# A change to a kernel

A Trainium2 kernel in raw Bass. Each change is traced through the code before it is run; then its result is given, and at the end why.

## The inputs

From the reference program:

~~~python
kernel_name = 'mk_cond_seq_d1_seqx_r2_440f1b'
~~~

The reference program's inputs, by name, type and shape:

~~~text
x: float32 [8, 512, 576]
cond_1152: float32 [8, 576]
L0_cond_qkv_w: float32 [576, 1728]
L0_cond_qkv_b: float32 [1728]
L0_cond_out_w: float32 [576, 576]
L0_cond_out_b: float32 [576]
L0_cond_w1: float32 [576, 2304]
L0_cond_b1: float32 [2304]
L0_cond_w2: float32 [2304, 576]
L0_cond_b2: float32 [576]
L0_cond_ada_w: float32 [576, 3456]
L0_cond_ada_b: float32 [3456]
~~~

## The kernel

This version passes the check below. Parts that the changes do not touch are left out, as marked.

~~~python
import concourse.bass as bass
from concourse import mybir
F32 = mybir.dt.float32
F32R = mybir.dt.float32r
ACT = mybir.ActivationFunctionType
ALU = mybir.AluOpType
AX_X = mybir.AxisListType.X
B, T, D = 8, 512, 576
H, HD = 16, 36
E = 4 * D
P = 128
EPS = 1e-6
NT = T // P
NK = 5
TAIL = D - 4 * P
DP = NK * P
NQ = 4
HQ = H // NQ
NC = 2 * D // P
QW = HQ * HD
UN = 2 * H
VW = 2 * HD + 1
MW = HD + 2
HALF = D // 2
NJ = E // P
YA = 256
YB = D - YA
T_BANK = (1, 0, 1, 0, 0)
# ... lines 29 to 31 left out
def v_count(uses, half, t):
    place = half * NT + t
    if uses.jobs is PROLOGUE:
        return place
    return uses.b * 2 * NT + place + (0 if place >= NT + 2 else 2 * NT)
def p_batch(uses, c):
    if uses.jobs is PROLOGUE:
        return 0
    return uses.b if c == NC - 1 else uses.b + 1
# ... lines 41 to 43 left out
    def __init__(self, nc, base):
        self.nc, self.at = nc, base
    def tile(self, name, shape, dtype=F32):
        n = 4
        for s in shape[1:]:
            n *= s
        t = self.nc.alloc_sbuf_tensor_at(name, shape, dtype, offset=self.at)
        self.at += (n + 31) // 32 * 32
        return t
def f32(ap):
# ... lines 54 to 73 stand in the diff
def in_order(jobs):
    return [j for k in list(range(UN)) + ["flush"] for j in jobs[k]]
PROLOGUE = ([("T", k) for k in range(NK)] + [("P", c) for c in range(NC - 1)]
# ... lines 77 to 83 stand in the diff
        self.first, self.jobs, self.b = first, jobs, b
    def full(self, job):
        return self.first + self.jobs.index(job) + 1
    def before(self, job):
# ... lines 88 to 101 stand in the diff
    base = (nc.sbuf_base + 63) // 64 * 64
    lay = Layout(nc, base)
    sem = nc.alloc_semaphore
    mods = nc.dram_tensor("mods", [6, B, D], F32, kind="Internal").ap()
    qk_scr = nc.dram_tensor("qk_scr", [B, 2, 2 * D, T], F32, kind="Internal").ap()
    x1 = nc.dram_tensor("x1", [B, T, D], F32, kind="Internal").ap()
    bias_o = nc.dram_tensor("bias_o", [D], F32, kind="Internal").ap()
    ident = lay.tile("ident", [P, P])
    stats = lay.tile("stats", [P, NT, 2, 6])
    moments = lay.tile("moments", [P, NT, 2])
# ... lines 112 to 116 left out
    merge_f = lay.tile("merge_f", [VW, MW])
    merge = lay.tile("merge", [VW, MW], F32R)
    bqk_sb = lay.tile("bqk_sb", [P, NC])
    rowmax = lay.tile("rowmax", [P, NT, H])
    rden = lay.tile("rden", [P, 4, NT, 1])
    negmax = lay.tile("negmax", [HQ, 2, T], F32R)
    wqk_hi = lay.tile("wqk_hi", [P, NK, 2 * D], F32R)
    wqk_lo = lay.tile("wqk_lo", [P, NK - 1, 2 * D], F32R)
    wv_hi = lay.tile("wv_hi", [P, NK, D], F32R)
    wv_lo = lay.tile("wv_lo", [P, NK - 1, D], F32R)
    wo_hi = lay.tile("wo_hi", [P, NK, D], F32R)
# ... lines 128 to 134 stand in the diff
    resid_tmp = lay.tile("resid_tmp", [P, D])
    c2_sb = lay.tile("c2_sb", [P, D])
    m2_sb = lay.tile("m2_sb", [P, D])
    pv_hi = lay.tile("pv_hi", [VW, 2, T], F32R)
    pv_at = lay.at
    pv_lo = lay.tile("pv_lo", [VW, 2, T], F32R)
    pv_end = lay.at
    lay.at = pv_at
    pv_f = lay.tile("pv_f", [VW, 2, T])
    assert lay.at == pv_end
    shared = lay.at
    qs = [lay.tile(f"qs{i}", [3 * HD + 2, HQ, T], F32R) for i in range(2)]
    ks = [lay.tile(f"ks{i}", [3 * HD + 2, HQ, T], F32R) for i in range(2)]
    v_sb = lay.tile("v_sb", [P, NT, H, VW], F32R)
    e_at = lay.at
    e_lo = lay.tile("e_lo", [P, 2, 2 * T], F32R)
    e_hi = lay.tile("e_hi", [P, 2, 2 * T], F32R)
    a_end = lay.at
    lay.at = e_at
    e_f = lay.tile("e_f", [P, 2, 2 * T])
    lay.at = e_at
    at_hi = lay.tile("at_hi", [P, 2, NK, P], F32R)
    at_lo = lay.tile("at_lo", [P, 2, NK, P], F32R)
    lay.at = shared
# ... lines 159 to 166 left out
    assert lay.at <= a_end <= nc.sbuf_usable_end, (lay.at, a_end)
    lay.at = phase_base
# ... lines 169 to 176 left out
    z_hi = lay.tile("z_hi", [P, NK, T], F32R)
    z_lo = lay.tile("z_lo", [P, NK, T], F32R)
    g_f = lay.tile("g_f", [P, 2, T])
    h_hi = lay.tile("h_hi", [P, 2, T], F32R)
    h_lo = lay.tile("h_lo", [P, 2, T], F32R)
# ... lines 182 to 185 left out
    lay.at = raw_at
    raw2 = [lay.tile(f"raw2_{i}", [P, RAW]) for i in range(3)]
    assert lay.at <= b_end <= nc.sbuf_usable_end, b_end
    mm = [nc.alloc_psum_tensor(f"mm{i}", [P, 512], F32) for i in range(2)]
    pv = [nc.alloc_psum_tensor(f"pv{i}", [P, 512], F32) for i in range(2)]
    sct = nc.alloc_psum_tensor("sct", [P, 2, 512], F32)
    scs = nc.alloc_psum_tensor("scs", [P, 2, 512], F32)
    y_pair = pv
    y_own = [sct[:, 0, :], sct[:, 1, :], scs[:, 0, :], scs[:, 1, :]]
    def at_psum(t, part):
        return scs[:, t % 2, :] if part == 0 else pv[t % 2][:, 0:P]
# ... lines 197 to 210 left out
    mm_full = sem("mm_full")
# ... lines 212 to 221 left out
    ytmp_done = sem("ytmp_done")
    yhi_done = sem("yhi_done")
    y_done = sem("y_done")
# ... lines 225 to 227 left out
    vhi_done = sem("vhi_done")
    v_done = sem("v_done")
    stack_in = [sem(f"stack_in{i}") for i in range(2)]
    scs_full = sem("scs_full")
    scs_free = sem("scs_free")
    neg_hi = sem("neg_hi")
    neg_done = sem("neg_done")
    rows_in = [sem(f"rows_in{i}") for i in range(2)]
    sct_full = sem("sct_full")
    sct_free = sem("sct_free")
# ... lines 238 to 246 stand in the diff
    at_hi_done = sem("at_hi_done")
    at_done = sem("at_done")
    yb_done = sem("yb_done")
    r_add = sem("r_add")
    x1_out = sem("x1_out")
    sp_steps = sem("sp_steps")
    a_over = sem("a_over")
    sems_b = {n: sem("b_" + n) for n in (
        "small w_hi w_lo mm_full xn_in xr_in modt_in m5_in chain var_done rstd_done c5_done"
        " scaled xhat_done ztmp_done zhi_done z_done g_done hhi_done h_done m2_done yo_done"
        " o_add out").split()}
    def gather_mod(eng, section, b, done):
        src = mods[section:section + 2, b, :]
        for n in range(2):
            eng.dma_start(modt[:, n, 0:4], src[n, 0:4 * P].rearrange("(k p) -> p k", p=P)).then_inc(done, 16)
        tail = src[:, 4 * P:D].rearrange("s (p o) -> p s o", o=1)
        eng.dma_start(modt[0:TAIL, :, 4:5], tail).then_inc(done, 16)
        eng.dma_start(modt[TAIL:P, :, 4:5], tail).then_inc(done, 16)
    def load_rows(eng, dst, src, done):
        eng.dma_start(dst[:, 0:4, :], src[0:4 * P, :].rearrange("(k p) n -> p k n", p=P)).then_inc(done, 16)
        eng.dma_start(dst[0:TAIL, 4, :], src[4 * P:D, :]).then_inc(done, 16)
        eng.dma_start(dst[TAIL:P, 4, :], src[4 * P:D, :]).then_inc(done, 16)
# ... lines 269 to 273 left out
    def _(sp):
        def write_chunk(b, c):
            sp.wait_ge(p_done, b * NC + c + 1)
            sp.dma_start(qk_scr[b, :, c * P:(c + 1) * P, :].rearrange("h p t -> p h t"),
                         f32(dense[:, c % 2, :, :])).then_inc(dense_out[c % 2], 16)
        def load_stack(b, q, units=None):
            for c in CHUNKS[q] if q == 0 else (CHUNKS[q][0] - 1,) + CHUNKS[q]:
                sp.wait_ge(dense_out[c % 2], slot_writes(b, c) + 16)
                sp.sem_inc(sp_steps, 1)
            if units is not None:
                sp.wait_ge(sct_full, units)
            par = q % 2
            for dst, first, parts in ((qs[par], 0, (0, 1, 0)), (ks[par], QW, (0, 0, 1))):
                at = 2 * QW * q + first
                for n, part in enumerate(parts):
                    sp.dma_start(f32(dst[n * HD:(n + 1) * HD, :, :]),
                                 qk_scr[b, part, at:at + QW, :].rearrange("(i r) t -> r i t", r=HD)
# ... lines 291 to 296 left out
        def load_x(b, done):
            for t in range(NT):
                sp.dma_start(xt[:, t, 0:D], x[b, t * P:(t + 1) * P, :]).then_inc(done, 16)
        for s in dense_out:
            sp.sem_inc(s, 16)
        sp.sem_inc(x1_out, 16)
# ... lines 303 to 323 left out
        for i, w in enumerate((wv, wo)):
# ... lines 325 to 329 left out
        for c in range(3):
            write_chunk(0, c)
# ... lines 332 to 338 left out
        for c in range(3, 5):
            write_chunk(0, c)
        load_stack(0, 1)
        for c in range(5, NC - 1):
            write_chunk(0, c)
        load_neg(1, 0)
        def body(b, has_next):
            if has_next:
                sp.wait_ge(x1_out, b * 64 + 16)
                load_x(b + 1, xn_in)
                sp.wait_ge(y_done, b * NK + NK)
                gather_mod(sp, 0, b + 1, modt_in)
            write_chunk(b, NC - 1)
            load_neg(b * NQ + 2, 1)
            load_stack(b, 2, b * UN + 8 + 1)
            if has_next:
                write_chunk(b + 1, 0)
                sp.wait_ge(mm_full, body_uses(b, has_next).full(("T", NK - 1)))
            sp.wait_ge(x1_out, b * 64 + 16)
            load_x(b, xr_in)
            sp.dma_start(m2_sb[:, :], mods[2, b].partition_broadcast(P)).then_inc(m2_in, 16)
            sp.dma_start(c2_sb[:, :], bias_o.partition_broadcast(P)).then_inc(m2_in, 16)
            if has_next:
                write_chunk(b + 1, 1)
            load_neg(b * NQ + 3, 2)
            load_stack(b, 3, b * UN + 16 + 1)
            if has_next:
                for c in (2, 3, 4):
                    write_chunk(b + 1, c)
            load_neg(b * NQ + 4, 3)
            if has_next:
                load_stack(b + 1, 0, b * UN + 24 + 1)
                write_chunk(b + 1, 5)
                load_neg(b * NQ + 5, 0)
                write_chunk(b + 1, 6)
                load_stack(b + 1, 1, b * UN + UN + 1)
                write_chunk(b + 1, 7)
            for t in range(NT):
                sp.wait_ge(r_add, b * NT + t + 2)
                sp.dma_start(x1[b, t * P:(t + 1) * P, :], xt[:, t, 0:D]).then_inc(x1_out, 16)
        with sp.Fori(0, B - 1) as b:
            body(b, True)
        body(B - 1, False)
        sp.wait_ge(x1_out, 64 * B + 16)
        s = sems_b
        sp.wait_ge(a_over, 4)
        sp.dma_start(b1_sb[:, :], b1).then_inc(s["small"], 16)
        for n in range(10):
# ... lines 387 to 389 left out
            slot, done = raw2[n % 3], s_rawk[n % 3]
            if n < 4:
                sp.dma_start(slot[:, :], w1[n * P:(n + 1) * P, :]).then_inc(done, 16)
            elif n == 4:
                sp.dma_start(slot[0:TAIL, :], w1[4 * P:D, :]).then_inc(done, 16)
                sp.dma_start(slot[TAIL:P, :], w1[4 * P:D, :]).then_inc(done, 16)
            else:
                j = 4 * (n - 5)
                m = min(4, NJ - j)
                sp.dma_start(slot[:, 0:m * D].rearrange("p (j n) -> p j n", n=D),
                             w2[j * P:(j + m) * P, :].rearrange("(j p) n -> p j n", p=P)).then_inc(done, 16)
# ... lines 401 to 419 left out
        sp.sem_inc(s["out"], 16)
# ... lines 421 to 425 left out
    def _(pool):
        def inverse_deviation(count, var_sem, done):
            pool.wait_ge(var_sem, NT * count)
            pool.tensor_tensor(rstd[:, :], moments[:, :, 1], eps_half[:, 0, :], ALU.add).then_inc(done, 1)
            pool.wait_ge(done, 2 * count - 1)
            pool.tensor_tensor(rstd[:, :], rstd[:, :], eps_half[:, 1, :], ALU.pow).then_inc(done, 1)
        for n, (m, v) in enumerate(((ident[:, :], 0.0), (nident[:, :], 0.0), (merge_f[:, :], 0.0),
# ... lines 433 to 436 left out
        for n, (m, fill) in enumerate(((ident, 1.0), (nident, -1.0))):
# ... lines 438 to 444 left out
        pool.affine_select(out=merge_f[:, :], in_=merge_f[:, :], compare_op=ALU.not_equal, fill=1.0,
                           base=-HD, pattern=[[-1, MW]], channel_multiplier=1).then_inc(s_const, 1)
# ... lines 447 to 451 left out
            pool.wait_ge(s_mod_out[i], 48)
        pool.wait_ge(s_bo_out, 16)
        for i in range(2):
            pool.wait_ge(s_const, 10 + i)
            pool.memset(f32(ks[i][96:3 * HD + 2, :, :]), 1.0).then_inc(s_const, 1)
        pool.wait_ge(s_const, 12)
        pool.memset(f32(v_sb[:, :, :, VW - 1:VW]), 1.0).then_inc(s_const, 1)
        pool.sem_inc(r_add, 1)
        def body(b, has_next):
            for h in range(H):
# ... lines 462 to 468 stand in the diff
                    pool.tensor_tensor(c2_sb[:, :], c2_sb[:, :], m2_sb[:, :], ALU.mult).then_inc(c2_done, 1)
                    pool.wait_ge(c2_done, b * (NT + 1) + 1)
                    pool.wait_ge(xr_in, b * 64 + 64)
                if H // 2 + 2 <= h < H // 2 + 2 + NT:
                    t = h - H // 2 - 2
                    pool.tensor_tensor(xt[:, t, 0:D], xt[:, t, 0:D], c2_sb[:, :], ALU.add).then_inc(c2_done, 1)
            for t in range(NT):
                if t == 0:
                    pool.wait_ge(c2_done, b * (NT + 1) + NT + 1)
                pool.wait_ge(yb_done, b * 2 * NT + 2 * t + 3)
# ... lines 479 to 483 left out
        pool.sem_inc(a_over, 1)
# ... lines 485 to 499 left out
    def _(act):
        def chunk_hi(b, c, uses):
            act.wait_ge(mm_full, uses.full(("P", c)))
            act.wait_ge(dense_out[c % 2], slot_writes(b, c))
            act.activation(dense[:, c % 2, 0, :], mm[uses.bank(("P", c))][:, :], ACT.Identity,
                           bias=bqk_sb[:, c:c + 1]).then_inc(p_hi, 1)
        def v_high(half, t, uses):
            act.wait_ge(mm_full, uses.full(("V", half, t)))
            hd = H // 2
            act.activation(v_sb[:, t, half * hd:(half + 1) * hd, 0:HD],
                           mm[uses.bank(("V", half, t))][:, 0:HALF].rearrange("p (h d) -> p h d", d=HD),
                           ACT.Copy).then_inc(vhi_done, 1)
        def modulate(b, k, uses):
# ... lines 513 to 524 stand in the diff
            act.wait_ge(s_rawk[n], 48)
            act.activation(dst[:, :, col:col + D], raw[2 + n % 2][:, :, :], ACT.Copy).then_inc(s_w_hi, 1)
        act.wait_ge(s_const, 9)
        act.activation(merge[:, :], merge_f[:, :], ACT.Copy).then_inc(s_const, 1)
        pro = Uses(0, PROLOGUE)
        for k in range(NK):
            modulate(0, k, pro)
        for c in range(NC - 1):
            chunk_hi(0, c, pro)
        for half, t in [(0, t) for t in range(NT)] + [(1, 0), (1, 1)]:
            v_high(half, t, pro)
# ... lines 536 to 547 stand in the diff
            for unit in range(UN):
                n = b * UN + unit
                act.wait_ge(sct_full, n + 2)
                act.wait_ge(pv_done, n + 1)
                act.activation(e_f[:, unit % 2, :].rearrange("p (k t) -> p k t", k=2), sct[:, :, :],
                               ACT.Exp, scale=SCALE).then_inc(sct_free, 1)
                act.wait_ge(sct_free, n + 2)
                act.activation(e_hi[:, unit % 2, :], e_f[:, unit % 2, :], ACT.Copy).then_inc(ehi_done, 1)
                for job in JOBS[has_next][unit]:
                    if job[0] == "P":
                        chunk_hi(p_batch(uses, job[1]), job[1], uses)
                    elif job[0] == "V":
                        v_high(job[1], job[2], uses)
# ... lines 561 to 567 stand in the diff
                        act.wait_ge(mm_full, uses.full(job))
# ... lines 569 to 575 stand in the diff
            for t in range(NT):
                if t == 2 and has_next:
                    v_high(1, 1, uses)
                for n, (lo, hi) in enumerate(((0, 4), (4, 5))):
                    act.wait_ge(x_full, b * 2 * NT + 2 * t + n + 1)
                    if t >= 2 and n == 0:
                        act.wait_ge(mm_full, uses.full(("Y", t - 2, 1)))
                    act.activation(at_hi[:, t % 2, lo:hi, :], at_psum(t, n).rearrange("p (k t) -> p k t", t=P),
                                   ACT.Copy).then_inc(at_hi_done, 1)
        with act.Fori(0, B - 1) as b:
# ... lines 586 to 588 left out
        act.sem_inc(a_over, 1)
        s = sems_b
        for n in range(10):
            act.wait_ge(s_rawk[n % 3], 48 + 16 * (n // 3 + 1) + (16 if n % 3 == 1 and n >= 4 else 0))
            if n < 5:
                dst, src = w1_hi[:, n, :], raw2[n % 3][:, :]
            else:
                j = 4 * (n - 5)
                m = min(4, NJ - j)
                dst, src = w2_hi[:, j:j + m, :], raw2[n % 3][:, 0:m * D].rearrange("p (j n) -> p j n", n=D)
            act.activation(dst, src, ACT.Copy).then_inc(s["w_hi"], 1)
        def modulate_b(b, k, full):
            act.wait_ge(s["mm_full"], full)
# ... lines 602 to 605 left out
            elif not (isinstance(b, int) and b == 0):
                act.wait_ge(s["h_done"], b * NJ + k - 1)
            act.activation(g_f[:, k % 2, :], mm[T_BANK[k]][:, :], ACT.Identity, bias=modt[:, 0, k:k + 1],
                           scale=modt[:, 1, k:k + 1]).then_inc(s["ztmp_done"], 1)
            act.wait_ge(s["ztmp_done"], b * NK + k + 1)
            act.activation(z_hi[:, k, :], g_f[:, k % 2, :], ACT.Copy).then_inc(s["zhi_done"], 1)
        def body_b(b, has_next):
            for j in range(NJ):
                act.wait_ge(s["mm_full"], b * (NK + NJ) + NK + j + 1)
                if j >= 2:
                    act.wait_ge(s["m2_done"], b * NJ + j - 1)
                act.activation(g_f[:, j % 2, :], mm[(j + 1) % 2][:, :], ACT.Gelu_apprx_tanh,
                               bias=b1_sb[:, j:j + 1]).then_inc(s["g_done"], 1)
                act.wait_ge(s["g_done"], b * NJ + j + 2)
                act.activation(h_hi[:, j % 2, :], g_f[:, j % 2, :], ACT.Copy).then_inc(s["hhi_done"], 1)
# ... lines 621 to 623 left out
        act.sem_inc(s["g_done"], 1)
# ... lines 625 to 631 left out
    def _(dve):
        def moments_of(b, tile_in, in_sem, ch, done, t):
            if t == 0:
                dve.wait_ge(in_sem, b * 64 + 64)
            dve.bn_stats(stats[:, t, 0, :], tile_in[:, t, 0:HALF]).then_inc(ch, 1)
            dve.bn_stats(stats[:, t, 1, :], tile_in[:, t, HALF:D]).then_inc(ch, 1)
            dve.wait_ge(ch, b * 3 * NT + 3 * t + 2)
            dve.sem_inc(ch, 1)
            dve.bn_aggr(moments[:, t, :], stats[:, t, :, :]).then_inc(done, 1)
        def normalise(b, tile, rs, sc, done, t):
            if t == 0:
                dve.wait_ge(rs, b * 2 + 2)
            dve.tensor_scalar(tile[:, t, 0:D], tile[:, t, 0:D], moments[:, t, 0:1], rstd[:, t:t + 1],
# ... lines 645 to 653 stand in the diff
            dve.scalar_tensor_tensor(dense[:, c % 2, 1, :], mm[bank][:, :], bqk_sb[:, c:c + 1],
                                     f32(dense[:, c % 2, 0, :]), ALU.add, ALU.subtract).then_inc(p_done, 1)
        def v_low(half, t, uses):
            dve.wait_ge(vhi_done, v_count(uses, half, t) + 1)
            heads = slice(half * H // 2, (half + 1) * H // 2)
            dve.tensor_tensor(v_sb[:, t, heads, HD:2 * HD],
                              mm[uses.bank(("V", half, t))][:, 0:HALF].rearrange("p (h d) -> p h d", d=HD),
                              f32(v_sb[:, t, heads, 0:HD]), ALU.subtract).then_inc(v_done, 1)
        def max_of(n, q, tile):
            dve.wait_ge(scs_full, n + 1)
            i, t = divmod(tile, NT)
            dve.tensor_reduce(rowmax[:, t, q * HQ + i:q * HQ + i + 1], scs[:, tile % 2, :], AX_X, ALU.max
                              ).then_inc(scs_free, 1)
        def neg_low(count, q, uses):
            bank = uses.bank(("M", q))
            dve.wait_ge(neg_hi, count)
            dve.tensor_tensor(negmax[:, 1, :], mm[bank][0:HQ, :], f32(negmax[:, 0, :]), ALU.subtract
                              ).then_inc(neg_done, 1)
        dve.sem_inc(yb_done, 1)
# ... lines 673 to 691 left out
        def weights_low(n):
# ... lines 693 to 695 left out
            dve.tensor_tensor(dst[:, :, col:col + D], r[:, 0:4, :], f32(hi[:, 0:4, col:col + D]), ALU.subtract
                              ).then_inc(s_w_lo, 1)
            dve.tensor_tensor(hi[TAIL:P, 4, col:col + D], r[TAIL:P, 4, :], f32(hi[TAIL:P, 4, col:col + D]),
                              ALU.subtract).then_inc(s_w_lo, 1)
        for s in range(2):
            mod_half(s, 0)
            mod_half(s, 1)
        weights_low(0)
        weights_low(1)
        pro = Uses(0, PROLOGUE)
        for s in range(2, 6):
            mod_half(s, 0)
            mod_half(s, 1)
# ... lines 709 to 716 stand in the diff
            cols = slice(half * HALF, (half + 1) * HALF)
            dve.wait_ge(s_bo_full, half + 1)
            dve.tensor_tensor(bo_row[:, cols], pv[half][0:1, 0:HALF], bo_row[:, cols], ALU.add).then_inc(s_bo_done, 1)
        for c in range(3, NC - 1):
            chunk_low(0, c, pro)
        for half, t in [(0, t) for t in range(NT)] + [(1, 0), (1, 1)]:
            if t == 0:
                dve.wait_ge(s_const, 13)
            v_low(half, t, pro)
# ... lines 726 to 735 stand in the diff
                              rden[:, h % 4, :, :].to_broadcast([P, NT, HD]), ALU.mult).then_inc(o_done, 1)
        def body(b, has_next):
            uses = body_uses(b, has_next)
            for unit in range(UN):
                q, u = divmod(unit, 8)
# ... lines 741 to 747 stand in the diff
                                  ALU.subtract).then_inc(elo_done, 1)
                for job in JOBS[has_next][unit]:
                    if job[0] == "P":
                        chunk_low(p_batch(uses, job[1]), job[1], uses)
# ... lines 752 to 774 stand in the diff
                v_low(1, 0, uses)
            def transposed_low(t):
                for n, (lo, hi) in enumerate(((0, 4), (4, 5))):
                    dve.wait_ge(at_hi_done, b * 2 * NT + 2 * t + n + 1)
                    dve.tensor_tensor(at_lo[:, t % 2, lo:hi, :], at_psum(t, n).rearrange("p (k t) -> p k t", t=P),
                                      f32(at_hi[:, t % 2, lo:hi, :]), ALU.subtract).then_inc(at_done, 1)
            def times_m2(t):
                for half in range(2):
                    bank = uses.bank(("Y", t, half))
                    cols = slice(half * HALF, (half + 1) * HALF)
                    dve.wait_ge(mm_full, uses.full(("Y", t, half)))
# ... lines 786 to 789 left out
                    dve.tensor_tensor(resid_tmp[:, cols], mm[bank][:, 0:HALF], m2_sb[:, cols], ALU.mult
# ... lines 791 to 803 left out
        dve.sem_inc(a_over, 1)
        s = sems_b
        dve.sem_inc(s["yo_done"], 1)
        dve.sem_inc(s["o_add"], 1)
        for n in range(10):
            dve.wait_ge(s["w_hi"], n + 1)
            r = raw2[n % 3]
            if n < 4:
                dve.tensor_tensor(w1_lo[:, n, :], r[:, :], f32(w1_hi[:, n, :]), ALU.subtract).then_inc(s["w_lo"], 1)
            elif n == 4:
                dve.tensor_tensor(w1_hi[TAIL:P, 4, :], r[TAIL:P, :], f32(w1_hi[TAIL:P, 4, :]),
                                  ALU.subtract).then_inc(s["w_lo"], 1)
            else:
                j = 4 * (n - 5)
                m = min(4, NJ - j)
                dve.tensor_tensor(w2_lo[:, j:j + m, :], r[:, 0:m * D].rearrange("p (j n) -> p j n", n=D),
                                  f32(w2_hi[:, j:j + m, :]), ALU.subtract).then_inc(s["w_lo"], 1)
        def norm_b(b, first):
            if first:
# ... lines 823 to 829 left out
        def hidden_low(b, j):
            dve.wait_ge(s["hhi_done"], b * NJ + j + 1)
            dve.tensor_tensor(h_lo[:, j % 2, :], g_f[:, j % 2, :], f32(h_hi[:, j % 2, :]), ALU.subtract
                              ).then_inc(s["h_done"], 1)
        def z_low(b, k):
            dve.wait_ge(s["zhi_done"], b * NK + k + 1)
            dve.tensor_tensor(z_lo[:, k, :], g_f[:, k % 2, :], f32(z_hi[:, k, :]), ALU.subtract
                              ).then_inc(s["z_done"], 1)
        def add_sums(b, t):
# ... lines 839 to 842 left out
            pair = y_pair[t // 2][:, YA * (t % 2):YA * (t % 2) + YA]
            dve.tensor_tensor(y_out[:, 0:YA], pair, m5_sb[:, 0:YA], ALU.mult).then_inc(s["yo_done"], 1)
# ... lines 845 to 870 left out
    def _(pe):
        def bank_free(uses, job):
            b, last = uses.b, uses.before(job)
            if last is None:
                if uses.jobs is not PROLOGUE:
                    pe.wait_ge(yb_done, b * 2 * NT + 1)
                return
            kind, n = last[0], last[1]
            prologue = uses.jobs is PROLOGUE
            if kind == "T":
                pe.wait_ge(ytmp_done, (0 if prologue else b + 1) * NK + n + 1)
            elif kind == "P":
                pe.wait_ge(p_done, p_batch(uses, n) * NC + n + 1)
            elif kind == "V":
# ... lines 885 to 892 stand in the diff
            for k in chunks:
                if before is not None:
                    before(k)
                terms = [(w_hi, y_h), (w_hi, y_l)] + ([(w_lo, y_h)] if k < NK - 1 else [])
                for n, (w, y) in enumerate(terms):
                    last = pe.matmul(acc, w(k), y(k), start=(k == 0 and n == 0), stop=(k == NK - 1 and n == 1))
            return last
        def project(b, c, uses, part=None):
            job = ("P", c)
            if part != 1:
                bank_free(uses, job)
                if c == 0:
                    pe.wait_ge(y_done, b * NK + NK)
            cols = slice(c * P, (c + 1) * P)
            last = split_product(mm[uses.bank(job)][:, :], lambda k: wqk_hi[:, k, cols],
                                 lambda k: wqk_lo[:, k, cols], lambda k: y_hi[:, k, :],
                                 lambda k: y_lo[:, k, :], (range(NK), range(2), range(2, NK))[
                                     0 if part is None else part + 1])
            if part != 0:
                last.then_inc(mm_full, 1)
        def project_v(half, t, uses):
            job = ("V", half, t)
            bank = uses.bank(job)
            bank_free(uses, job)
            cols = slice(half * HALF, (half + 1) * HALF)
            toks = slice(t * P, (t + 1) * P)
            acc = mm[bank][:, 0:HALF]
            n = 0
            for k in range(NK - 1):
                for lhs, rhs in ((y_hi, wv_hi), (y_hi, wv_lo), (y_lo, wv_hi)):
                    pe.matmul(acc, lhs[:, k, toks], rhs[:, k, cols], start=(n == 0), stop=False)
                    n += 1
            pe.matmul(acc, y_hi[:, 4, toks], wv_hi[:, 4, cols], start=False, stop=False)
            pe.matmul(acc, y_lo[:, 4, toks], wv_hi[:, 4, cols], start=False, stop=True).then_inc(mm_full, 1)
        def transpose_y(k, uses):
            job = ("T", k)
            bank = uses.bank(job)
            bank_free(uses, job)
            for t in range(NT):
                last = pe.transpose(mm[bank][:, t * P:(t + 1) * P], xt[:, t, k * P:(k + 1) * P], ident[:, :])
            last.then_inc(mm_full, 1)
# ... lines 934 to 939 left out
        def maxima(q, uses):
            job = ("M", q)
            bank = uses.bank(job)
            bank_free(uses, job)
            for t in range(NT):
                last = pe.matmul(mm[bank][0:HQ, t * P:(t + 1) * P], rowmax[:, t, q * HQ:(q + 1) * HQ],
                                 nident[:, :], start=True, stop=True)
            last.then_inc(mm_full, 1)
        pe.wait_ge(s_cond, 4)
        for s in range(6):
            pe.wait_ge(s_ada[s % 2], 48 * (s // 2 + 1))
            for half in range(2):
                if s >= 1:
                    pe.wait_ge(s_mod_row, 2 * s - 1 + half)
                for k in range(NK):
                    rows = P if k < NK - 1 else TAIL
                    last = pe.matmul(scs[0:B, half, 0:HALF], cond_s[0:rows, k, :],
                                     raw[s % 2][0:rows, k, half * HALF:(half + 1) * HALF],
                                     start=(k == 0), stop=(k == NK - 1))
                last.then_inc(s_mod_full, 1)
        pro = Uses(0, PROLOGUE)
# ... lines 961 to 968 left out
        for half in range(2):
            for k in range(NK):
                rows = P if k < NK - 1 else TAIL
                last = pe.matmul(pv[half][0:1, 0:HALF], bv_sb[0:rows, k:k + 1],
                                 raw[3][0:rows, k, half * HALF:(half + 1) * HALF],
                                 start=(k == 0), stop=(k == NK - 1))
            last.then_inc(s_bo_full, 1)
        for c in range(3, NC - 1):
# ... lines 977 to 984 left out
        pe.wait_ge(scs_free, N_SCORE)
        maxima(0, pro)
        pe.sem_inc(sct_full, 1)
        pe.sem_inc(pv_done, 2)
        pe.wait_ge(s_w_lo, 8)
        pe.wait_ge(s_const, 13)
        pe.wait_ge(v_done, NT + 2)
        pe.wait_ge(s_bo_done, 2)
        pe.wait_ge(neg_done, 1)
# ... lines 994 to 1001 stand in the diff
                                     e[:, unit % 2, kk * T:(kk + 1) * T],
# ... lines 1003 to 1017 stand in the diff
                q, u = divmod(unit, 8)
                h = unit // 2
                par = q % 2
                if u == 0:
                    pe.wait_ge(stack_in[par], b * 192 + 96 * (q // 2) + 96)
                    pe.wait_ge(rows_in[par], b * 64 + 32 * (q // 2) + 32)
                if unit == 0:
                    pe.wait_ge(v_done, b * 2 * NT + NT)
                if unit == UN // 2:
                    pe.wait_ge(v_done, b * 2 * NT + 2 * NT)
                pe.wait_ge(sct_free, b * UN + unit + 1)
                for kk in range(2):
                    kt = 2 * (unit % 2) + kk
# ... lines 1031 to 1036 stand in the diff
                if tiles and tiles[0] == 0:
                    nb = b if q < 3 else b + 1
                    pe.wait_ge(stack_in[nq % 2], nb * 192 + 96 * (nq // 2) + 96)
                for tile in tiles[:1]:
                    scores(sn + tile, nq, tile)
                for job in JOBS[has_next][unit]:
                    if job[0] == "P":
                        project(p_batch(uses, job[1]), job[1], uses, 1)
                    elif job[0] == "V":
                        project_v(job[1], job[2], uses)
                    elif job[0] == "T":
# ... lines 1048 to 1050 left out
                for job in JOBS[has_next].get(unit + 1, ()):
                    if job[0] == "P":
                        project(p_batch(uses, job[1]), job[1], uses, 0)
                for tile in tiles[1:2]:
                    scores(sn + tile, nq, tile)
                if unit >= 1:
                    product(b, unit - 1)
                for tile in tiles[2:]:
                    scores(sn + tile, nq, tile)
                for job in JOBS[has_next][unit]:
# ... lines 1061 to 1073 stand in the diff
                for n, chunks in enumerate((range(4), (4,))):
                    if t >= 2:
                        pe.wait_ge(at_done, b * 2 * NT + 2 * (t - 2) + n + 1)
                    for m, k in enumerate(chunks):
                        last = pe.transpose(at_psum(t, n)[:, m * P:(m + 1) * P], attn[:, t, k * P:(k + 1) * P],
                                            ident[:, :])
                    last.then_inc(x_full, 1)
            def output(t):
                pe.wait_ge(at_done, b * 2 * NT + 2 * t + 2)
                for half in range(2):
                    job = ("Y", t, half)
                    bank = uses.bank(job)
                    bank_free(uses, job)
                    cols = slice(half * HALF, (half + 1) * HALF)
                    acc = mm[bank][:, 0:HALF]
# ... lines 1089 to 1094 left out
                    pe.matmul(acc, at_lo[:, t % 2, 4, :], wo_hi[:, 4, cols], start=False, stop=True
                              ).then_inc(mm_full, 1)
            pe.wait_ge(o_done, b * (H + 1) + H + 1)
# ... lines 1098 to 1108 left out
        pe.wait_ge(mm_full, len(PROLOGUE) + N_BODY * (B - 1) + len(in_order(JOBS[False])))
        pe.sem_inc(a_over, 1)
        s = sems_b
        pe.wait_ge(s["w_lo"], 10)
        def transpose_b(b, k):
            bank = T_BANK[k]
# ... lines 1115 to 1118 left out
            elif not (isinstance(b, int) and b == 0):
                pe.wait_ge(s["g_done"], b * NJ + k)
            for t in range(NT):
                last = pe.transpose(mm[bank][:, t * P:(t + 1) * P], xn[:, t, k * P:(k + 1) * P], ident[:, :])
            last.then_inc(s["mm_full"], 1)
        def up(b, j):
            bank = (j + 1) % 2
# ... lines 1126 to 1130 left out
            split_product(mm[bank][:, :], lambda k: w1_hi[:, k, cols], lambda k: w1_lo[:, k, cols],
                          lambda k: z_hi[:, k, :], lambda k: z_lo[:, k, :],
                          before=(lambda k: pe.wait_ge(s["z_done"], b * NK + k + 1)) if j == 0 else None
                          ).then_inc(s["mm_full"], 1)
        def down(b, j):
# ... lines 1136 to 1138 left out
            for t in range(NT):
                toks = slice(t * P, (t + 1) * P)
                pair = y_pair[t // 2][:, YA * (t % 2):YA * (t % 2) + YA]
                for n, (lhs, rhs) in enumerate(((h_hi, w2_hi), (h_hi, w2_lo), (h_lo, w2_hi))):
                    pe.matmul(pair, lhs[:, j % 2, toks], rhs[:, j, 0:YA],
                              start=(j == 0 and n == 0 and t % 2 == 0), stop=(j == NJ - 1 and n == 2),
                              skip_group_check=True)
                    last = pe.matmul(y_own[t][:, 0:YB], lhs[:, j % 2, toks], rhs[:, j, YA:D],
                                     start=(j == 0 and n == 0), stop=(j == NJ - 1 and n == 2))
            return last.then_inc(s["m2_done"], 1)
# ... lines 1149 to 1171 left out
def kernel(**inputs):
# ... lines 1173 to 1178 left out
    wqk = qkv_w[:, :2 * D].reshape(D, 2, NQ, QW).transpose(0, 2, 1, 3).reshape(D, 2 * D)
    bqk = qkv_b[:2 * D].reshape(2, NQ, QW).transpose(1, 0, 2).reshape(NC, P).T
    laid = {
        "x": a["x"], "cond_t": a["cond_1152"].T, "wqk": wqk, "bqk": bqk,
        "wv": qkv_w[:, 2 * D:], "bv": qkv_b[2 * D:], "wo": a["out_w"], "bo": a["out_b"],
        "w1": a["w1"], "b1": a["b1"].reshape(NJ, P).T, "w2": a["w2"], "b2": a["b2"],
# ... lines 1185 to 1188 left out
    for name, v in laid.items():
        v = _np.ascontiguousarray(v)
        arrays[f"in_{name}"] = v
        args.append(nc.dram_tensor(f"in_{name}", v.shape, _mybir.dt.from_np(v.dtype), kind="ExternalInput").ap())
    args.append(nc.dram_tensor("out_x", (B, T, D), F32, kind="ExternalOutput").ap())
# ... lines 1194 to 1196 left out
~~~

## The check

Each version is built for the chip and then run in the instruction-level simulator with its race detector on. The run must end, and the outputs must be finite and agree with the reference within bounds. A version can fail by a data race, a semaphore race, a deadlock, NaN or inf, wrong values, a read of memory that it has not written, or a refusal by the build. The simulator fills memory that was never written with NaN and refuses most reads of bytes that still belong to an earlier tile. The race detector takes semaphore waits and drains, with what follows from them, as order. Queue order serves between TensorE's matmuls and transposes, except in the row-tile case below; on another engine it does not order a compute instruction's write after an earlier compute instruction's read, whatever the distance. It also counts as data races, when nothing orders them, two engines on one PSUM bank and 32-partition quadrant, reads included; two matmuls from different row tiles of one tiling mode into one bank and quadrant; and two Pool instructions in which different Q7 cores both read or both write the same 16 partitions, the cores being counted from each operand's start partition. A wait on an engine's compute instruction covers its earlier compute instructions. Most reads of SBUF or PSUM bytes last written under another tensor's name are refused, padding included.

## Change 1, to the kernel above

~~~diff
--- before.py
+++ after.py
@@ -54,20 +54,16 @@
     return ap.bitcast(F32)
 def unit_jobs(has_next):
     jobs = {unit: [] for unit in range(UN)}
-    jobs[2], jobs[3], jobs[4] = [("P", NC - 1)], [("V", 1, 2)], [("V", 1, 3)]
+    jobs[1], jobs[3], jobs[5] = [("P", NC - 1)], [("V", 1, 2)], [("V", 1, 3)]
     if has_next:
-        jobs[7], jobs[8], jobs[9] = [("T", 0), ("T", 1)], [("T", 2), ("T", 3)], [("T", 4)]
-        for c, unit in enumerate((11, 13, 15, 19, 21, 24, 31)):
+        jobs[10], jobs[11], jobs[12] = [("T", 0), ("T", 1)], [("T", 2), ("T", 3)], [("T", 4)]
+        for c, unit in enumerate((14, 16, 19, 22, 25, 28, 30)):
             jobs[unit] = [("P", c)]
-        for t, unit in enumerate((17, 22, 26, 28)):
+        for t, unit in enumerate((17, 20, 23, 26)):
             jobs[unit] = [("V", 0, t)]
-    for h in range(H - 2):
-        jobs[2 * h + 4].append(("O", h))
     for q in range(NQ if has_next else NQ - 1):
         jobs[8 * q + 6].append(("M", (q + 1) % NQ))
-    jobs["flush"] = [("O", H - 2)] + ([("P", 7)] if has_next else []) + [("O", H - 1)]
-    if has_next:
-        jobs["flush"] += [("V", 1, 0), ("V", 1, 1)]
+    jobs["flush"] = [("P", 7), ("V", 1, 0), ("V", 1, 1)] if has_next else []
     for t in range(NT):
         jobs["flush"] += [("Y", t, 0), ("Y", t, 1)]
     return jobs
@@ -77,7 +73,8 @@
             + [("V", 0, t) for t in range(NT)] + [("V", 1, 0), ("V", 1, 1), ("M", 0)])
 JOBS = {True: unit_jobs(True), False: unit_jobs(False)}
 N_BODY = len(in_order(JOBS[True]))
-SCORE_TILES = {1: (0, 1), 2: (2, 3, 4), 3: (5, 6, 7), 4: (8, 9, 10), 5: (11, 12, 13), 6: (14, 15)}
+assert N_BODY % 2 == 0
+SCORE_TILES = {2: (0, 1, 2), 3: (3, 4, 5), 4: (6, 7, 8), 5: (9, 10, 11, 12), 6: (13, 14, 15)}
 N_SCORE = HQ * NT
 class Uses:
     def __init__(self, first, jobs, b=0):
@@ -88,14 +85,7 @@
         earlier = [j for j in self.jobs[:self.jobs.index(job)] if self.bank(j) == self.bank(job)]
         return earlier[-1] if earlier else None
     def bank(self, job):
-        kind = job[0]
-        if kind == "T":
-            return job[1] % 2
-        if kind == "Y":
-            return job[2]
-        if self.jobs is PROLOGUE:
-            return self.jobs.index(job) % 2
-        return 1 if kind in ("M", "O") or job == ("V", 1, 1) else 0
+        return (self.first + self.jobs.index(job)) % 2
 def body_uses(b, has_next):
     return Uses(b * N_BODY + len(PROLOGUE), in_order(JOBS[has_next]), b)
 def conditioned_block(nc, x, cond_t, wqk, bqk, wv, bv, wo, bo, w1, b1, w2, b2, ada_w, ada_b, out):
@@ -128,7 +118,7 @@
     wo_lo = lay.tile("wo_lo", [P, NK - 1, D], F32R)
     y_hi = lay.tile("y_hi", [P, NK, T], F32R)
     y_lo = lay.tile("y_lo", [P, NK, T], F32R)
-    y_tmp = lay.tile("y_tmp", [P, T])
+    y_tmp = lay.tile("y_tmp", [P, 2, T])
     dense = lay.tile("dense", [P, 2, 2, T], F32R)
     xt = lay.tile("xt", [P, NT, DP])
     attn = lay.tile("attn", [P, NT, DP])
@@ -238,9 +228,9 @@
     ehi_done = sem("ehi_done")
     elo_done = sem("elo_done")
     pv_done = sem("pv_done")
-    pv_out = sem("pv_out")
     pvhi_done = sem("pvhi_done")
     pvlo_done = sem("pvlo_done")
+    o_full = sem("o_full")
     rden_done = sem("rden_done")
     o_done = sem("o_done")
     x_full = sem("x_full")
@@ -462,7 +452,7 @@
                 pool.wait_ge(pvhi_done, b * H + h + 1)
                 pool.tensor_tensor(pv_lo[:, h % 2, :], pv_f[:, h % 2, :], f32(pv_hi[:, h % 2, :]), ALU.subtract
                                    ).then_inc(pvlo_done, 1)
-                if h == 1 and has_next:
+                if h == 2 and has_next:
                     inverse_deviation(b + 2, var_done, rstd_done)
                 if h == H // 2 + 2:
                     pool.wait_ge(m2_in, b * 32 + 32)
@@ -513,12 +503,12 @@
             act.wait_ge(mm_full, uses.full(("T", k)))
             if k == 0:
                 act.wait_ge(modt_in, b * 64 + 64)
-            else:
-                act.wait_ge(y_done, b * NK + k)
-            act.activation(y_tmp[:, :], mm[uses.bank(("T", k))][:, :], ACT.Identity,
+            if k >= 2:
+                act.wait_ge(y_done, b * NK + k - 1)
+            act.activation(y_tmp[:, k % 2, :], mm[uses.bank(("T", k))][:, :], ACT.Identity,
                            bias=modt[:, 0, k:k + 1], scale=modt[:, 1, k:k + 1]).then_inc(ytmp_done, 1)
             act.wait_ge(ytmp_done, b * NK + k + 1)
-            act.activation(y_hi[:, k, :], y_tmp[:, :], ACT.Copy).then_inc(yhi_done, 1)
+            act.activation(y_hi[:, k, :], y_tmp[:, k % 2, :], ACT.Copy).then_inc(yhi_done, 1)
         act.wait_ge(s_small, 48 + 96 + 64)
         act.activation(cond_e[:, :, :], cond_sb[:, :, :], ACT.Exp, scale=-1.0).then_inc(s_cond, 1)
         for n, (dst, col) in enumerate(((wqk_hi, 0), (wqk_hi, D), (wv_hi, 0), (wo_hi, 0))):
@@ -536,12 +526,11 @@
         act.wait_ge(mm_full, pro.full(("M", 0)))
         act.activation(negmax[:, 0, :], mm[pro.bank(("M", 0))][0:HQ, :], ACT.Copy).then_inc(neg_hi, 1)
         act.sem_inc(sct_free, 1)
-        act.sem_inc(pv_out, 2)
-        def head_out(b, h, uses):
+        def head_out(b, h):
             act.wait_ge(pv_done, b * UN + 2 * h + 4)
             if h >= 2:
-                act.wait_ge(mm_full, uses.full(("O", h - 2)))
-            act.activation(pv_f[:, h % 2, :], pv[h % 2][0:VW, :], ACT.Copy).then_inc(pv_out, 1)
+                act.wait_ge(o_full, b * H + h - 1)
+            act.activation(pv_f[:, h % 2, :], pv[h % 2][0:VW, :], ACT.Copy)
             act.activation(pv_hi[:, h % 2, :], pv[h % 2][0:VW, :], ACT.Copy).then_inc(pvhi_done, 1)
         def body(b, has_next):
             uses = body_uses(b, has_next)
@@ -561,7 +550,7 @@
                     elif job[0] == "T":
                         modulate(b + 1, job[1], uses)
                 if unit % 2 == 0 and unit >= 2:
-                    head_out(b, unit // 2 - 1, uses)
+                    head_out(b, unit // 2 - 1)
                 for job in JOBS[has_next][unit]:
                     if job[0] == "M":
                         q = job[1]
@@ -569,7 +558,7 @@
                         before = (q - 1) % NQ
                         act.wait_ge(rows_in[before % 2], b * 64 + 32 * (before // 2) + 32)
                         act.activation(negmax[:, 0, :], mm[uses.bank(job)][0:HQ, :], ACT.Copy).then_inc(neg_hi, 1)
-            head_out(b, H - 1, uses)
+            head_out(b, H - 1)
             if has_next:
                 chunk_hi(b + 1, 7, uses)
                 v_high(1, 0, uses)
@@ -645,9 +634,10 @@
                               ALU.subtract, ALU.mult).then_inc(sc, 1)
             dve.wait_ge(sc, b * NT + t + 1)
             dve.tensor_copy(tile[:, t, D:DP], tile[:, t, 4 * P:D]).then_inc(done, 1)
-        def y_low(b, k, hi_sem, hi_t, lo_t, tmp, done):
-            dve.wait_ge(hi_sem, b * NK + k + 1)
-            dve.tensor_tensor(lo_t[:, k, :], tmp[:, :], f32(hi_t[:, k, :]), ALU.subtract).then_inc(done, 1)
+        def y_low(b, k):
+            dve.wait_ge(yhi_done, b * NK + k + 1)
+            dve.tensor_tensor(y_lo[:, k, :], y_tmp[:, k % 2, :], f32(y_hi[:, k, :]), ALU.subtract
+                              ).then_inc(y_done, 1)
         def chunk_low(b, c, uses):
             dve.wait_ge(p_hi, b * NC + c + 1)
             bank = uses.bank(("P", c))
@@ -709,8 +699,7 @@
         weights_low(2)
         weights_low(3)
         for k in range(NK):
-            dve.wait_ge(ytmp_done, k + 1)
-            y_low(0, k, yhi_done, y_hi, y_lo, y_tmp, y_done)
+            y_low(0, k)
         for c in range(3):
             chunk_low(0, c, pro)
         for half in range(2):
@@ -726,10 +715,9 @@
         for n in range(N_SCORE):
             max_of(n, 0, n)
         neg_low(1, 0, pro)
-        def norm(b, h, uses):
-            bank = uses.bank(("O", h))
-            dve.wait_ge(mm_full, uses.full(("O", h)))
-            src = mm[bank][:, 0:NT * 64].rearrange("p (t c) -> p t c", c=64)
+        def norm(b, h):
+            dve.wait_ge(o_full, b * H + h + 1)
+            src = pv[h % 2][:, 0:NT * 64].rearrange("p (t c) -> p t c", c=64)
             dve.reciprocal(rden[:, h % 4, :, :], src[:, :, HD:HD + 1]).then_inc(rden_done, 1)
             dve.wait_ge(rden_done, b * H + h + 1)
             dve.tensor_tensor(attn[:, :, h * HD:(h + 1) * HD], src[:, :, 0:HD],
@@ -741,7 +729,11 @@
                 n = b * UN + unit
                 tiles = SCORE_TILES.get(u, ()) if q < 3 or has_next else ()
                 sn = (b * NQ + q + 1) * N_SCORE
-                for tile in tiles[:2]:
+                for tile in tiles[:1]:
+                    max_of(sn + tile, (q + 1) % NQ, tile)
+                if unit % 2 == 0 and unit >= 4:
+                    norm(b, unit // 2 - 2)
+                for tile in tiles[1:2]:
                     max_of(sn + tile, (q + 1) % NQ, tile)
                 dve.wait_ge(ehi_done, n + 1)
                 dve.tensor_tensor(e_lo[:, unit % 2, :], e_f[:, unit % 2, :], f32(e_hi[:, unit % 2, :]),
@@ -752,23 +744,21 @@
                     elif job[0] == "V":
                         v_low(job[1], job[2], uses)
                     elif job[0] == "T":
-                        y_low(b + 1, job[1], yhi_done, y_hi, y_lo, y_tmp, y_done)
+                        y_low(b + 1, job[1])
                 for tile in tiles[2:]:
                     max_of(sn + tile, (q + 1) % NQ, tile)
                 for job in JOBS[has_next][unit]:
                     if job[0] == "M":
                         neg_low(b * NQ + q + 2, job[1], uses)
-                    elif job[0] == "O":
-                        norm(b, job[1], uses)
                 if has_next:
-                    for t in {3: (0, 1), 4: (2, 3)}.get(unit, ()):
+                    for t in {6: (0, 1), 7: (2, 3)}.get(unit, ()):
                         moments_of(b + 1, xt, xn_in, chain, var_done, t)
-                    for t in {5: (0, 1), 6: (2, 3)}.get(unit, ()):
+                    for t in {8: (0, 1), 9: (2, 3)}.get(unit, ()):
                         normalise(b + 1, xt, rstd_done, scaled, xhat_done, t)
-            norm(b, H - 2, uses)
+            norm(b, H - 2)
             if has_next:
                 chunk_low(b + 1, 7, uses)
-            norm(b, H - 1, uses)
+            norm(b, H - 1)
             dve.wait_ge(o_done, b * (H + 1) + H)
             dve.tensor_copy(attn[:, :, D:DP], attn[:, :, 4 * P:D]).then_inc(o_done, 1)
             if has_next:
@@ -885,8 +875,6 @@
                 pe.wait_ge(v_done, v_count(uses, n, last[2]) + 1)
             elif kind == "M":
                 pe.wait_ge(neg_done, 1 if prologue else b * NQ + (n - 1) % NQ + 2)
-            elif kind == "O":
-                pe.wait_ge(o_done, b * (H + 1) + n + 1)
             else:
                 pe.wait_ge(yb_done, b * 2 * NT + 2 * n + last[2] + 2)
         def split_product(acc, w_hi, w_lo, y_h, y_l, chunks=range(NK), before=None):
@@ -994,8 +982,8 @@
         def product(b, unit):
             h, pair = divmod(unit, 2)
             pe.wait_ge(elo_done, b * UN + unit + 1)
-            if pair == 0:
-                pe.wait_ge(pv_out, b * H + h + 1)
+            if pair == 0 and h >= 2:
+                pe.wait_ge(o_done, b * (H + 1) + h - 1)
             for kk in range(2):
                 for part, e in enumerate((e_hi, e_lo)):
                     last = pe.matmul(pv[h % 2][0:VW, :], v_sb[:, 2 * pair + kk, h, :],
@@ -1003,15 +991,13 @@
                                      start=(pair == 0 and kk == 0 and part == 0),
                                      stop=(pair == 1 and kk == 1 and part == 1))
             last.then_inc(pv_done, 1)
-        def merge_head(b, h, uses):
-            job = ("O", h)
+        def merge_head(b, h):
             pe.wait_ge(pvlo_done, b * H + h + 1)
-            bank_free(uses, job)
             for t in range(NT):
                 for n, part in enumerate((pv_hi, pv_lo)):
-                    last = pe.matmul(mm[uses.bank(job)][:, 64 * t:64 * t + MW], part[:, h % 2, t * P:(t + 1) * P],
+                    last = pe.matmul(pv[h % 2][:, 64 * t:64 * t + MW], part[:, h % 2, t * P:(t + 1) * P],
                                      merge[:, :], start=(n == 0), stop=(n == 1))
-            last.then_inc(mm_full, 1)
+            last.then_inc(o_full, 1)
         def body(b, has_next):
             uses = body_uses(b, has_next)
             for unit in range(UN):
@@ -1031,6 +1017,8 @@
                     last = pe.matmul(sct[:, kk, :], ks[par][:, h % HQ, kt * P:(kt + 1) * P],
                                      qs[par][:, h % HQ, :], start=True, stop=True)
                 last.then_inc(sct_full, 1)
+                if unit % 2 == 0 and unit >= 4:
+                    merge_head(b, unit // 2 - 2)
                 nq = (q + 1) % NQ
                 tiles = SCORE_TILES.get(u, ()) if q < 3 or has_next else ()
                 sn = (b * NQ + q + 1) * N_SCORE
@@ -1061,13 +1049,11 @@
                     if job[0] == "M":
                         pe.wait_ge(scs_free, sn + N_SCORE)
                         maxima(job[1], uses)
-                    elif job[0] == "O":
-                        merge_head(b, job[1], uses)
             product(b, UN - 1)
-            merge_head(b, H - 2, uses)
+            merge_head(b, H - 2)
             if has_next:
                 project(b + 1, 7, uses)
-            merge_head(b, H - 1, uses)
+            merge_head(b, H - 1)
             if has_next:
                 project_v(1, 0, uses)
             def transpose_attn(t):
~~~

### Trace

1. The hunks in order.
- `unit_jobs`: P8 to unit 1, V to 3 and 5, T to 10-12, P0..P6 to 14, 16, 19, 22, 25, 28, 30, V(0,t) to 17, 20, 23, 26. O jobs leave.
- `assert N_BODY % 2 == 0`; `SCORE_TILES` now runs over units 2-6.
- `Uses.bank`: parity of `first + index`, for the `mm` banks.
- `y_tmp`: `[P, 2, T]`, 2048 bytes more per partition.
- Semaphores: `pv_out` out, `o_full` in.
- Pool: `inverse_deviation` at h == 2.
- ACT: `modulate` uses slot k%2; `head_out` waits on `o_full`.
- DVE: `y_low` and its prologue wait; `norm` reads `pv[h % 2]`, called at even units from 4; moments at 6-7, normalise at 8-9.
- PE: the "O" case of `bank_free` goes; `product` waits on `o_done`; `merge_head` writes `pv[h % 2]`, called at even units from 4.
- No hunk touches the SP stream.

2. Job counts and banks. Body with next: P8, two V, five T, seven P, four V, four M, then P7, two V, eight Y. 3+5+7+4+4+3+8 = 34, so the assertion holds. The prologue has 5+8+4+2+1 = 20 jobs. Bank is then index parity: P8 0, V12 1, V13 0, M1 1, T0..T4 0,1,0,1,0, P0 1, M2 0, P1 1, V00 0. Is a symbolic `first` reduced to an integer index? The coefficients 34 and 20 are even, so its parity is fixed; how the builder evaluates it is not printed, and no verdict rests on that.

3. Does a split P job meet another job in its bank? Part 0 goes out one unit earlier, before that unit's M. M stands at 6, 14, 22, 30 and no P stands at 7, 15, 23 or 31. P0 part 0 (unit 13, bank 1) waits on T3's `ytmp_done`; P4 part 0 (unit 24, bank 0) waits on M3's `neg_done`. Closed by `bank_free`.

4. Can the `pv` sharing race? Take h=0. `product` completes at units 1 and 2; ACT `head_out` at unit 2 waits `pv_done` 4 (2 seeded + 2 products) and reads `pv[0]` twice. The second read increments `pvhi_done`, covering the first. Pool makes `pv_lo`; PE `merge_head(0)` at unit 4 waits `pvlo_done` 1 and overwrites `pv[0]`. DVE `norm(0)` waits `o_full` 1. Product 4 (h=2, unit 5) waits `o_done >= 1`, norm 0's last read. The neighbouring head's open group is in `pv[1]`. The Trainium skill's PSUM page says `first_mm` clears only its own bank and quadrants, so that group keeps its bits. At the batch edge, `output(3)` waits for all `at_done` of the old `pv` readers. Closed.

5. Is `pv_f` (same bytes as `pv_lo`) rewritten early? `head_out(h)` waits `o_full >= b*H + h - 1`, meaning merge h-2, which read `pv_lo`. For h < 2, the `pv_done` wait on this batch's product covers the previous batch's merges on PE. Closed.

6. Is a `y_tmp` slot reused early? k=2 waits `y_done` b*NK+1, i.e. `y_low(0)`, which itself followed the ACT copy through `yhi_done`. For k=0,1 of a later batch, `mm_full` of T follows P0, which waited on all five `y_done`. Dropping the prologue `ytmp_done` wait is harmless: `yhi_done` covers the earlier ACT write. Closed.

7. Does Pool stall the heads at h=2? It waits `var_done` from DVE units 6-7, after `pv_lo(2)` is issued. `merge_head(2)` at unit 8 needs only that `pv_lo`, and DVE's normalise is at the end of unit 8. Closed. The space total cannot be formed, since tiles and the limit are left out.

8. Does the unchanged SP order still suit the moved P units? With b=0 SP runs: `write_chunk(b, NC - 1)`, `load_neg(b * NQ + 2, 1)`, `load_stack(b, 2, ...)`, `write_chunk(b + 1, 0)`, the T4 wait, `load_x`, `write_chunk(b + 1, 1)`, then `load_neg(b * NQ + 3, 2)`.
`write_chunk(1, 1)` waits `p_done >= 1*9 + 1 + 1 = 11`. The prologue gives 8, P8 at unit 1 gives 9, P0 at unit 14 gives 10, and P1 gives 11. P1 is now `jobs[16]`; it was unit 13.

9. What does PE need to pass the start of unit 16? There q=2, u=0, par=0: `pe.wait_ge(rows_in[par], b * 64 + 32 * (q // 2) + 32)`, which is 64. `load_neg`'s body is left out, but its calls fix the count. Slot 0 gets `load_neg(1, 0)` in the prologue, matching the wait of 32 at q=0. Within a body come one for q=2 and one for the next batch's q=0, matching the 64 per batch. So 64 needs `load_neg(3, 2)`.

10. The two sides together:
- PE stands at `rows_in[0] >= 64` at the head of unit 16.
- SP must pass `p_done >= 11` before it issues `load_neg(3, 2)`.
- `p_done` 11 comes from DVE `chunk_low(1, 1)`, after ACT `chunk_hi`, after `mm_full` of P1.
- `project(..., part 0)` in unit 15 carries no increment (`if part != 0`). The increment is in part 1, issued in unit 16 after the `rows_in` wait.

This is a closed cycle PE → SP → DVE → ACT → PE. Can anything else release it? ACT and DVE must wait for P1's `mm_full`, and the SP queue holds `load_neg` behind its own wait. Nothing does. In the old schedule P1 at unit 13 finished ahead of unit 16, so the cycle was absent.

11. Another place of the same kind: unit 24 needs `rows_in[1]` from `load_neg(b*NQ+4, 3)`, behind `write_chunk(b+1, 4)`, and P4 is now unit 25 (it was 21). That would block too. P5 at 28 stands before unit 32's need and is fine.

12. Weighing: the `pv`, `pv_f` and `y_tmp` reuses close. The first certain fault is at unit 16 of the first batch: the `rows_in` wait on PE and the `p_done` wait on SP each need the other, on every schedule. The unit 24 cycle lies behind it. The other doubts are the symbolic bank index and the space total. The forecast is a deadlock.

Verdict before the run: it deadlocks (chance of passing: 3 in 100).

### Result

The version deadlocked.

~~~text
DeadlockException: Deadlock detected!
simulate(): machine quiescent with 8 timeline(s) still parked — deadlock:
  Core 0: PE waits for SP, SP waits for DVE, DVE waits for PE.
  The program has branches, so an instruction said to be still to come may never run.
  Core 0: PE is stuck at I-4795 (EventSemaphore, just before kernel.py:1017): rows_in0 (Sem145) is 32 and must be >= 64. SP I-417 (DMACopy, kernel.py:285) would add 16, but comes 3 instructions after I-7992, where SP is stuck; 5 more instructions would add to it.
  Core 0: SP is stuck at I-7992 (FusedRegOps, just before kernel.py:267): p_done (Sem134) is 10 and must be >= 11. DVE I-2517 (TensorScalarPtr, kernel.py:644) adds 1 on each pass of its loop, and DVE is stuck in that loop at I-2865; 9 more instructions would add to it.
  Core 0: DVE is stuck at I-2865 (Reciprocal, kernel.py:721): o_full (Sem154) is 6 and must be >= 7. PE I-4381 (Matmult, kernel.py:998) adds 1 on each pass of its loop, and PE is stuck in that loop at I-4795; 31 more instructions would add to it.
  Core 0: ACT is stuck at I-1415 (EventSemaphore, just before kernel.py:541): sct_full (Sem147) is 17 and must be >= 18. PE I-4272 (Matmult, kernel.py:1017) adds 1 on each pass of its loop, and PE is stuck in that loop at I-4795; 63 more instructions would add to it.
  Core 0: PL is stuck at I-900 (TensorTensor, kernel.py:453): pvhi_done (Sem152) is 7 and must be >= 8. ACT I-1202 (Activation, kernel.py:534) adds 1 on
~~~

## Trying a fix

Steps 8 to 11 found it. PE's `rows_in0` 32 of 64 at line 1017 is step 9's wait; SP's `p_done` 10 of 11 is step 8's `write_chunk(1, 1)`. DVE's `o_full` 6 of 7 is `norm(0, 6)` behind PE. Both SP places need reordering.

~~~diff
--- before.py
+++ after.py
@@ -349,13 +349,14 @@
             sp.dma_start(m2_sb[:, :], mods[2, b].partition_broadcast(P)).then_inc(m2_in, 16)
             sp.dma_start(c2_sb[:, :], bias_o.partition_broadcast(P)).then_inc(m2_in, 16)
+            load_neg(b * NQ + 3, 2)
             if has_next:
                 write_chunk(b + 1, 1)
-            load_neg(b * NQ + 3, 2)
             load_stack(b, 3, b * UN + 16 + 1)
             if has_next:
-                for c in (2, 3, 4):
+                for c in (2, 3):
                     write_chunk(b + 1, c)
             load_neg(b * NQ + 4, 3)
             if has_next:
+                write_chunk(b + 1, 4)
                 load_stack(b + 1, 0, b * UN + 24 + 1)
                 write_chunk(b + 1, 5)
~~~

`load_neg` for q=2 now follows P0 and M2 of unit 14, and for q=3 it follows P3 and M3 of unit 22, so neither needs a later unit. P1 at 16 and P4 at 25 still precede the stack waits of units 18 and 26. The order of chunk writes and every count stay. The remaining risk is a race in the shared `pv` banks that the deadlock hid, or a left-out line, which keeps the forecast short of certain. Chance of passing: 84 in 100.

The patched version passed the check.

The run confirms that both moves together end the deadlock with race-free, correct results in the simulator; the patched version was not run on a chip. No run tested the move of chunk 4 alone. The patch cures the fault and keeps the whole change, chunk order included: each of the two chunk writes only gives up its place ahead of a `load_neg`. No printed line shows a further place to mend.

## Why change 1 failed

The rule comes from the code: each engine's queue stops at its own semaphore wait, so nothing that a wait on PE needs may be issued, on another queue, behind a wait on a result of work that PE issues only after that wait. The later work may stand in the same unit: P1's last part is issued in unit 16, after the `rows_in` wait at its head. Before the change P1 stood at unit 13 and P4 at unit 21, ahead of the `rows_in` waits of units 16 and 24. A chip would hang as well, since the cycle lies in the program's own waits; the Trainium skill, in its page Debugging Trainium Hangs, lists unsatisfiable semaphore waits as a cause of hangs.

The trace in hindsight. The forecast was right, and steps 8 to 10 decided it. Step 10 places DVE's need at `chunk_low(1, 1)`; the run shows DVE held earlier, at `norm` for h=6, behind the same PE wait. The second cycle, in step 11, was never reached in the failing version, because the first one stopped it. The patched version has neither. Step 9 took `load_neg`'s count from its calls because the body is left out; the message bears it out. The pass of the patched version also settles the doubts about bank parity and space.

To carry over. When jobs move later in a hand-scheduled kernel, walk every unchanged queue that waits on their results, and check that nothing needed ahead of the moved job's new place, in the same unit or an earlier one, is issued behind such a wait.
